# A change to a kernel

A Trainium2 kernel in raw Bass. Each change is traced through the code before it is run; then its result is given, and at the end why.

## The inputs

From the reference program:

~~~python
kernel_name = 'mk_sandwich_d1_jaxref_r8_5c4851'
_drawn_inputs = setup_inputs
def setup_inputs(seed: int=0):
    np.random.seed(seed)
    _w = jnp.asarray
    def _L0_attn_setup():
        import jax, jax.numpy as jnp
        import numpy as np
        B, L, IN_DIM = (4, 256, 128)
        H, D = (16, 64)
        OUT_DIM = 128
        key = jax.random.key(seed)
        k1, k2, k3 = jax.random.split(key, 3)
        inputs = jax.random.normal(k1, (B, L, IN_DIM), dtype=jnp.float32)
        W_qkv = jax.random.normal(k2, (IN_DIM, 3 * H * D), dtype=jnp.float32) * IN_DIM ** (-0.5)
        W_out = jax.random.normal(k3, (H * D, OUT_DIM), dtype=jnp.float32) * (H * D) ** (-0.5)
        return {'inputs': inputs, 'W_qkv': W_qkv, 'W_out': W_out}
    _L0_attn_in = _L0_attn_setup()
    def _L0_ffn_setup():
        import jax, jax.numpy as jnp
        import numpy as np
        D_MODEL = 128
        D_FF = 512
        N_EXPERTS = 8
        INIT_SCALE = 0.1
        def _trunc_normal(key, shape, std):
            return std * jax.random.truncated_normal(key, -2.0, 2.0, shape, dtype=jnp.float32)
        key = jax.random.key(seed)
        ks = jax.random.split(key, 5)
        x = jax.random.normal(ks[0], (4, 128, D_MODEL), dtype=jnp.float32)
        router_W = _trunc_normal(ks[1], (D_MODEL, N_EXPERTS), INIT_SCALE / np.sqrt(D_MODEL))
        router_b = jnp.zeros((N_EXPERTS,), dtype=jnp.float32)
        W1 = _trunc_normal(ks[2], (N_EXPERTS, D_MODEL, D_FF), INIT_SCALE / np.sqrt(D_MODEL))
        b1 = jnp.zeros((N_EXPERTS, D_FF), dtype=jnp.float32)
        W2 = _trunc_normal(ks[3], (N_EXPERTS, D_FF, D_MODEL), INIT_SCALE / np.sqrt(D_FF))
        b2 = jnp.zeros((N_EXPERTS, D_MODEL), dtype=jnp.float32)
        return {'x': x, 'router_W': router_W, 'router_b': router_b, 'W1': W1, 'b1': b1, 'W2': W2, 'b2': b2}
    _L0_ffn_in = _L0_ffn_setup()
    _d = {'L0_attn_inputs': _L0_attn_in['inputs'], 'L0_attn_W_qkv': _L0_attn_in['W_qkv'], 'L0_attn_W_out': _L0_attn_in['W_out'], 'L0_ffn_router_W': _L0_ffn_in['router_W'], 'L0_ffn_router_b': _L0_ffn_in['router_b'], 'L0_ffn_W1': _L0_ffn_in['W1'], 'L0_ffn_b1': _L0_ffn_in['b1'], 'L0_ffn_W2': _L0_ffn_in['W2'], 'L0_ffn_b2': _L0_ffn_in['b2']}
    _x0 = _d['L0_attn_inputs']
    _d['L0_attn_inputs'] = jax.random.normal(jax.random.fold_in(jax.random.key(seed), 1), (2, 1024, 128), dtype=_x0.dtype)
    del _x0
    return _d
def setup_inputs(seed=0):
    import zlib
    import numpy as np
    out = dict(_drawn_inputs(seed))
    spreads = {'L0_ffn_router_b': (0.0, 0.1), 'L0_ffn_b1': (0.0, 0.1), 'L0_ffn_b2': (0.0, 0.1)}
    factors = {}
    for name, (base, spread) in spreads.items():
        noise = np.random.default_rng([zlib.crc32(name.encode()), seed]).standard_normal(out[name].shape)
        drawn = base * np.exp(spread * noise) if base else spread * noise
        out[name] = jnp.asarray(drawn.astype(out[name].dtype))
    for name, factor in factors.items():
        out[name] = (out[name] * factor).astype(out[name].dtype)
    return out
~~~

## The kernel

This version passes the check below. Parts that the changes do not touch are left out, as marked.

~~~python
from contextlib import ExitStack
import concourse.bass as bass
from concourse import mybir
F32 = mybir.dt.float32
F32R = mybir.dt.float32r
BF16 = mybir.dt.bfloat16
F16 = mybir.dt.float16
ALU = mybir.AluOpType
ACT = mybir.ActivationFunctionType
AX_X = mybir.AxisListType.X
P = 128
EPS = 1e-5
# ... lines 13 to 49 left out
    first, mid, last = ring_uses(True, False), ring_uses(False, False), ring_uses(False, True)
# ... lines 51 to 55 left out
    for name, before, uses, at in (("pro", [], pro, 1), ("first", pro, first, 0), ("mid", back, mid, 0),
                                   ("last", back, last, 0), ("epi", last, epi, len(last))):
# ... lines 58 to 63 left out
def build(nc, x_d, wqkv_d, wout_d, rw_d, rb_d, w1_d, b1_d, w2_d, b2_d, out_d):
    B, L, D = x_d.shape
# ... lines 66 to 68 left out
    NE, _, F = w1_d.shape
    NT = B * L // P
    IT = L // P
    FT = F // P
    PW = (L + P) * IT // 2
    OFF = [(L + P) * j if j < IT // 2 else (L + P) * (IT - 1 - j) + P * (j + 1) for j in range(IT)]
    VC = DH + 1
    SCALE = DH ** -0.5
    assert B == 2 and IT == 8 and D == P and FT == 4 and NE == 8
    RING = ring_plan()
    with ExitStack() as ctx:
        def sb(name, shape, dt=F32):
            return ctx.enter_context(nc.sbuf_tensor(name, shape, dt))
        def sem(name):
            return ctx.enter_context(nc.semaphore(name))
# ... lines 84 to 90 stand in the diff
        mask_rows = sb("mask_rows", [P, 512])
        stats = sb("stats", [P, NT, 6])
        meanvar = sb("meanvar", [P, NT, 2])
        vareps = sb("vareps", [P, NT])
        std = sb("std", [P, NT])
        rstd = sb("rstd", [P, NT])
        s_x = sem("s_x")
        s_const = sem("s_const")
        s_pool = sem("s_pool")
        s_dve = sem("s_dve")
        s_var = sem("s_var")
# ... lines 102 to 119 left out
        s_exp = sem("s_exp")
        s_masked = sem("s_masked")
# ... lines 122 to 132 stand in the diff
                return main.enter_context(nc.sbuf_tensor(name, shape, dt))
            W = sbm("W", [P, 2, 3, P])
            wout = sbm("wout", [P, NPAIR * D])
# ... lines 136 to 138 left out
            K2 = sbm("K2", [P, 2, 2, L], F32R)
            q_lo = sbm("q_lo", [P, L], F32R)
# ... lines 141 to 146 stand in the diff
            mx = sbm("mx", [P, 2, IT])
            mh = sbm("mh", [IT, 2, P], F32R)
# ... lines 149 to 152 left out
            probs_hi = probs[:].bitcast(BF16).rearrange("p g (n t) -> p g n t", t=2)[:, :, :, 1]
# ... lines 154 to 169 left out
            def _(sp):
# ... lines 171 to 175 left out
                def stack_q(u, b):
                    sp.wait_ge(freed["Q"], 4 * u + 2)
                    for s in range(2):
                        (o0, o1), (t0, t1) = OWN[s], OTHER[s]
                        sp.dma_start(T1[t0:t1, b, s, :].bitcast(F32), q_lo[o0:o1, :].bitcast(F32)).then_inc(s_q_stacked, 16)
                        sp.dma_start(T2[o0:o1, b, s, :].bitcast(F32), T1[o0:o1, b, s, :].bitcast(F32)).then_inc(s_q_stacked, 16)
                def stack_k(u, b):
                    sp.wait_ge(freed["Q"], 4 * u + 4)
                    for s in range(2):
                        (o0, o1), (t0, t1) = OWN[s], OTHER[s]
                        sp.dma_start(K1[t0:t1, b, s, :].bitcast(F32), K1[o0:o1, b, s, :].bitcast(F32)).then_inc(s_k_stacked, 16)
                def max_rows(g, b, s):
                    t0 = OTHER[s][0]
                    for n, (part, ready) in enumerate(((mh, s_mh), (ml, freed["R"]))):
# ... lines 190 to 205 stand in the diff
                        b1 = (r // 2 + 1) % 2
                        if r in (0, 2) and (kind, i) == ("S", 0) and name != "last":
                            b = r // 2
                            sp.wait_ge(full["V"], 4 * p + 2 * b + 2)
                            sp.dma_start(W[:, b], w_slice(p + 1)).then_inc(w_loaded[b], 16)
                        if (kind, i) == ("Q", 1):
                            stack_q(u1, b1)
                        if (kind, i) == ("Q", 3):
                            stack_k(u1, b1)
                        if kind == "R":
                            max_rows(4 * p + r + 1, (r + 1) // 2 % 2, (r + 1) % 2)
                run_bodies(sp, body)
            @block.gpsimd
            def _(pool):
                n = [0]
                def link(ins):
                    n[0] += 1
                    ins.then_inc(s_pool, 1)
                    pool.wait_ge(s_pool, n[0])
                link(pool.memset(identf[:], 0.0))
                pool.affine_select(out=identf[:], in_=identf[:], compare_op=ALU.not_equal, fill=1.0, base=0,
                                   pattern=[[-1, P]], channel_multiplier=1).then_inc(s_const, 1)
                pool.memset(T2[:].bitcast(F32), 0.0).then_inc(s_const, 1)
                pool.memset(y_acc[:], 0.0).then_inc(s_const, 1)
                link(pool.memset(K2[:].bitcast(F32), 0.0))
                for s in range(2):
                    t0 = OTHER[s][0]
                    pool.memset(K2[t0:t0 + 2, :, s, :].bitcast(F32), 1.0).then_inc(s_const, 1)
# ... lines 234 to 239 stand in the diff
                def p_low(g, s, k):
                    pool.wait_ge(s_exp, NS * g + PIECES_UPTO[k])
                    pool.sem_inc(s_carry, 1)
                    if k == 0:
                        blocks = probs[:, s, :].rearrange("q (j c) -> q j c", c=L + P)[:, :, 0:P]
                    else:
                        blocks = probs[:, s, L // 2:].rearrange("q (j c) -> q j c", c=L)[:, :, L // 2:L // 2 + P]
                    pool.affine_select(out=blocks, in_=blocks, compare_op=ALU.is_ge, fill=0.0, base=0,
                                       pattern=[[0, 4], [1, P]], channel_multiplier=-1).then_inc(s_masked, 1)
# ... lines 249 to 253 left out
                def body(p, name):
                    for r, kind, i in stages(name):
                        if kind == "B":
                            p_low(4 * p + r, r % 2, 0)
                        if kind == "C":
                            p_low(4 * p + r - 1, (r - 1) % 2, 1)
# ... lines 260 to 262 left out
            def _(dve):
                n = [0]
                def link(ins):
                    n[0] += 1
                    ins.then_inc(s_dve, 1)
                    dve.wait_ge(s_dve, n[0])
# ... lines 269 to 272 left out
                for t in range(NT):
                    last = dve.bn_aggr(meanvar[:, t, :], stats[:, t, :])
                link(last)
                dve.tensor_scalar(vareps[:], meanvar[:, :, 1], EPS, None, ALU.add).then_inc(s_var, 1)
                dve.wait_ge(s_std, 1)
                link(dve.reciprocal(rstd[:], std[:]))
                for t in range(NT):
                    dve.tensor_scalar(xn[:, t, :], x_sb[:, t, :], meanvar[:, t, 0:1], rstd[:, t:t + 1],
                                      ALU.subtract, ALU.mult).then_inc(s_xn, 1)
# ... lines 282 to 289 stand in the diff
                    for s in range(2):
                        o0, o1 = OWN[s]
                        hi = (T1 if i < 2 else K1)[o0:o1, b, s, c:c + 512].bitcast(F32)
                        dst = q_lo[o0:o1, c:c + 512] if i < 2 else K2[o0:o1, b, s, c:c + 512]
                        last = dve.tensor_tensor(dst, ps_r[o0:o1, bank, :], hi, ALU.subtract)
# ... lines 295 to 320 left out
                def normalise(g, b, s, k, bank):
                    dve.wait_ge(full["O"], 2 * g + k + 1)
                    four = ps_r[:, bank, 0:4 * VC].rearrange("p (t c) -> p t c", t=4)
                    dve.reciprocal(rec[:, 4 * k:4 * k + 4], four[:, :, DH]).then_inc(s_rec, 1)
                    dve.wait_ge(s_rec, 2 * g + k + 1)
                    dve.tensor_tensor(o_sb[:, b, 4 * k:4 * k + 4, DH * s:DH * s + DH], four[:, :, 0:DH],
                                      rec[:, 4 * k:4 * k + 4].unsqueeze(2).to_broadcast([P, 4, DH]),
                                      ALU.mult).then_inc(freed["O"], 1)
# ... lines 329 to 397 left out
                def body(p, name):
                    for r, kind, i in stages(name):
                        g = 4 * p + r
                        u1, b1 = 2 * p + r // 2 + 1, (r // 2 + 1) % 2
                        bank = RING[name][(r, kind, i)][0] if kind in RING_KINDS else None
                        if kind == "S":
                            if i == 0 and not (name == "first" and r < 2):
                                act.wait_ge(full["O"], 2 * g - 2)
                            exps(g, r % 2, i)
                        if kind == "Q":
                            q_high(u1, b1, i, bank)
                        if kind == "V":
                            v_high(u1, b1, i, bank)
                        if kind == "T":
                            o_turned(u1 - 2, i, bank)
# ... lines 413 to 416 left out
            def _(pe):
# ... lines 418 to 453 left out
                def value_products(g, b, s, k, bank):
                    pe.wait_ge(s_plo, 8 * g + 4 * k + 4)
                    for e in range(4):
                        it = 4 * k + e
                        dst = ps_r[:, bank, VC * e:VC * e + VC]
                        for j in range(it + 1):
# ... lines 460 to 465 left out
                            last = pe.matmul(dst, lo, v_hi[:, b, j, s, 0:VC], start=False, stop=j == it,
                                             skip_group_check=True)
                    last.then_inc(full["O"], 1)
                def turn_outputs(u, b, c, bank):
                    pe.wait_ge(freed["O"], 4 * u + 2 + c + 1)
                    for t in range(4):
                        last = pe.transpose(ps_r[:, bank, P * t:P * t + P], o_sb[:, b, 4 * c + t, :], identf[:])
                    last.then_inc(full["T"], 1)
                def out_project(u, b, c, p, bank):
                    pe.wait_ge(freed["T"], 2 * u + c + 1)
                    for t in range(4):
# ... lines 477 to 483 stand in the diff
                                 ).then_inc(s_xt_full, 1)
# ... lines 485 to 534 left out
                for c in range(2):
                    bank, use = RING["epi"][(5, "T", c)]
                    wait_bank(use, NPAIR - 1)
                    turn_outputs(2 * NPAIR - 1, 1, c, bank)
# ... lines 539 to 558 stand in the diff
    ones_b = sb("ones_b", [P, P], BF16)
    before_b = sb("before_b", [P, P], BF16)
# ... lines 561 to 568 stand in the diff
    start = sb("start", [P, NE])
    place = sb("place", [P, NT, NE])
    slot_f = sb("slot_f", [P, NT])
    slot = sb("slot", [P, NT], mybir.dt.uint32)
    passed = sb("passed", [P, SLOTS, NE])
# ... lines 574 to 719 stand in the diff
                sh = 1 << k
# ... lines 721 to 853 stand in the diff
_OUTS = [((2, 1024, 128), 'float32')]
def kernel(**inputs):
# ... lines 856 to 861 left out
    for name in _INS:
        a = _np.ascontiguousarray(inputs[name])
        arrays[f"in_{name}_dram"] = a
        args.append(nc.dram_tensor(f"in_{name}_dram", a.shape, _mybir.dt.from_np(a.dtype), kind="ExternalInput").ap())
    for i, (shape, dtype) in enumerate(_OUTS):
        dt = _mybir.dt.from_np(_np.dtype(dtype))
        args.append(nc.dram_tensor(f"out_{i}_dram", shape, dt, kind="ExternalOutput").ap())
# ... lines 869 to 872 left out
~~~

## The check

Each version is built for the chip and then run in the instruction-level simulator with its race detector on. The run must end, and the outputs must be finite and agree with the reference within bounds. A version can fail by a data race, a semaphore race, a deadlock, NaN or inf, wrong values, a read of memory that it has not written, or a refusal by the build. The simulator fills memory that was never written with NaN and refuses most reads of bytes that still belong to an earlier tile.

## Change 1, to the kernel above

~~~diff
--- before.py
+++ after.py
@@ -84,7 +84,6 @@
         banks = ctx.enter_context(nc.psum_tensor("banks", [P, 8, 512], F32))
         ps_s, ps_m, ps_r = banks[:, 0:RING_S], banks[:, RING_S:RING_S + RING_M], banks[:, RING_S + RING_M:]
         x_sb = sb("x_sb", [P, NT, D])
-        xn = sb("xn", [P, NT, D])
         xnT = sb("xnT", [P, NT * P])
         y_acc = sb("y_acc", [P, NT, D])
         identf = sb("identf", [P, P])
@@ -122,11 +121,12 @@
         s_plo = sem("s_plo")
         s_rec = sem("s_rec")
         SLOTS = NT + NE
-        xs_d = nc.dram_tensor("xs_rows", [SLOTS * P, D], F32, kind="Internal").ap()
-        ys_d = nc.dram_tensor("ys_rows", [SLOTS * P, D], F32, kind="Internal").ap()
-        w1 = sb("w1", [P, NE, F])
-        s_zeroed = sem("s_zeroed")
-        s_w1 = sem("s_w1")
+        RW = 2 * D + 4
+        xs_d = nc.dram_tensor("xs_rows", [SLOTS * P, RW], F32, kind="Internal").ap()
+        blank = sb("blank", [P, RW])
+        weights = sb("weights", [P, NE, F + FT + D])
+        s_blank = sem("s_blank")
+        s_weights = sem("s_weights")
         main = ExitStack()
         with main:
             def sbm(name, shape, dt=F32):
@@ -141,6 +141,7 @@
             v_hi = sbm("v_hi", [P, 2, IT, 2, VC + 1], BF16)
             v_lo = sbm("v_lo", [P, 2, IT, 2, DH], F16)
             probs = sbm("probs", [P, 2, PW])
+            xn = probs[:, 0, 0:NT * D].rearrange("q (t d) -> q t d", d=D)
             probs_lo = sbm("probs_lo", [P, 2, PW], F16)
             junk = sbm("junk", [P, RING_M, 512], BF16)
             mx_half = sbm("mx_half", [P, 2, 2, IT])
@@ -190,16 +191,16 @@
                         sp.wait_ge(ready, g + 1)
                         sp.dma_start(T2[t0 + n:t0 + n + 1, b, s, :].bitcast(F32).rearrange(
                             "o (t i) -> o t i", i=P), part[:, s, :].bitcast(F32)).then_inc(s_m_rows, 16)
-                sp.wait_ge(s_const, 8)
-                xs_flat = xs_d.rearrange("(q k) d -> q (k d)", q=P)
-                for c0 in range(0, SLOTS * D, NT * D):
-                    c1 = min(SLOTS * D, c0 + NT * D)
-                    sp.dma_start(xs_flat[:, c0:c1], y_acc[:].rearrange("q t d -> q (t d)")[:, 0:c1 - c0]
-                                 ).then_inc(s_zeroed, 16)
                 stack_q(0, 0)
                 stack_k(0, 0)
                 max_rows(0, 0, 0)
-                sp.dma_start(w1[:], w1_d.rearrange("e r f -> r e f")).then_inc(s_w1, 16)
+                sp.wait_ge(s_const, 9)
+                sp.dma_start(xs_d.rearrange("(k q) c -> q k c", q=P),
+                             blank[:].unsqueeze(1).to_broadcast([P, SLOTS, RW])).then_inc(s_blank, 16)
+                sp.dma_start(weights[:, :, 0:F], w1_d.rearrange("e r f -> r e f")).then_inc(s_weights, 16)
+                sp.dma_start(weights[:, :, F + FT:], b2_d.partition_broadcast(P)).then_inc(s_weights, 16)
+                for f in range(FT):
+                    sp.dma_start(weights[:, :, F + f], b1_d.rearrange("e (f q) -> f q e", q=P)[f]).then_inc(s_weights, 16)
                 def body(p, name):
                     for r, kind, i in stages(name):
                         u1 = 2 * p + r // 2 + 1
@@ -234,6 +235,8 @@
                     pool.wait_ge(s_const, 4 + s)
                 pool.memset(mx_half[:], -3.0e38).then_inc(s_const, 1)
                 link(pool.memset(mask_rows[:], 0.0))
+                link(pool.memset(blank[:], 0.0))
+                pool.memset(blank[:, 2 * D + 1:2 * D + 2], float(NT * P)).then_inc(s_const, 1)
                 pool.affine_select(out=mask_rows[:, 512 - P:], in_=mask_rows[:, 512 - P:], compare_op=ALU.is_ge, fill=NEG,
                                    base=0, pattern=[[-1, P]], channel_multiplier=1).then_inc(s_const, 1)
                 pool.memset(v_hi[:, :, :, :, DH:], 1.0).then_inc(s_const, 1)
@@ -282,8 +285,7 @@
                 for c in range(0, 4):
                     dve.wait_ge(s_xt_full, 4 * c + 4)
                     dve.tensor_copy(xnT[:, 512 * c:512 * c + 512], banks[:, c, :]).then_inc(s_xt, 1)
-                dve.wait_ge(s_const, 8)
-                dve.wait_ge(s_zeroed, 32)
+                dve.wait_ge(s_const, 9)
                 def q_low(u, b, i, bank):
                     dve.wait_ge(s_hi, 4 * u + i + 1)
                     c = 512 * (i % 2)
@@ -477,7 +479,7 @@
                         last = pe.matmul(ps_r[:, bank, P * t:P * t + P], oT[:, c, P * t:P * t + P],
                                          wout[:, bass.ts(p, D)], start=True, stop=True)
                     last.then_inc(full["Y"], 1)
-                pe.wait_ge(s_const, 8)
+                pe.wait_ge(s_const, 9)
                 for t in range(NT):
                     pe.wait_ge(s_xn, t + 1)
                     pe.transpose(banks[:, t // 4, P * (t % 4):P * (t % 4) + P], xn[:, t, :], identf[:]
@@ -539,20 +541,31 @@
                     bank, use = RING["epi"][(5, "Y", c)]
                     wait_bank(use, NPAIR - 1)
                     out_project(2 * NPAIR - 1, 1, c, NPAIR - 1, bank)
-        moe(nc, ctx, sb, sem, x_sb, xn, xnT, y_acc, identf, stats, meanvar, vareps, std, rstd, banks,
-            rw_d, rb_d, w1, s_w1, b1_d, w2_d, b2_d, out_d, xs_d, ys_d, SLOTS, NT, D, NE, F, FT)
-def moe(nc, ctx, sb, sem, x_sb, xn, xnT, acc, identf, stats, meanvar, vareps, std, rstd, banks,
-        rw_d, rb_d, w1, s_w1, b1_d, w2_d, b2_d, out_d, xs_d, ys_d, SLOTS, NT, D, NE, F, FT):
+        moe(nc, ctx, sb, sem, x_sb, xnT, y_acc, identf, stats, meanvar, vareps, std, rstd, banks, rw_d, rb_d,
+            weights, s_weights, w2_d, out_d, xs_d, s_blank, SLOTS, NT, D, NE, F, FT)
+def moe(nc, ctx, sb, sem, x_sb, xnT, acc, identf, stats, meanvar, vareps, std, rstd, banks, rw_d, rb_d, weights,
+        s_weights, w2_d, out_d, xs_d, s_blank, SLOTS, NT, D, NE, F, FT):
     BODY = 4
-    ps_m, ps_r = banks[:, 4:6], banks[:, 6:8]
+    NB = SLOTS // BODY
     assert SLOTS % BODY == 0
     NC = NT // 4
+    RW = xs_d.shape[1]
+    AUX = RW - D
+    WW = F + FT + D
+    GATE, NUMBER, SHIFT = D, D + 1, D + 2
+    turned_bank, router_bank, rank_bank = 6, 7, 4
     w2 = sb("w2", [P, NE, FT, D])
-    b1_rows = sb("b1_rows", [P, NE, F])
-    b2_rows = sb("b2_rows", [P, NE, D])
     rw = sb("rw", [P, NE])
     rb = sb("rb", [P, NE])
+    rows = sb("rows", [P, NT, RW])
+    stats2 = sb("stats2", [P, NT, 6])
+    meanvar2 = sb("meanvar2", [P, NT, 2])
+    vareps2 = sb("vareps2", [P, NT])
+    std2 = sb("std2", [P, NT])
+    rstd2 = sb("rstd2", [P, NT])
+    offset2 = sb("offset2", [P, NT])
     logits = sb("logits", [P, NT, NE])
+    below = sb("below", [P, NT, NE])
     exps = sb("exps", [P, NT, NE])
     top1 = sb("top1", [P, NT, NE])
     top1_b = sb("top1_b", [P, NT * NE], BF16)
@@ -561,8 +574,8 @@
     falling = sb("falling", [P, NE])
     tile_no = sb("tile_no", [P, SLOTS])
     top_logit = sb("top_logit", [P, NT])
+    first_top = sb("first_top", [P, NT])
     den = sb("den", [P, NT])
-    ptop = sb("ptop", [P, NT])
     count_i = sb("count_i", [P, NE], mybir.dt.int32)
     tiles_i = sb("tiles_i", [P, NE], mybir.dt.int32)
     ends = sb("ends", [P, 4, NE + 4])
@@ -574,146 +587,164 @@
     expert_f = sb("expert_f", [P, SLOTS])
     expert = sb("expert", [P, SLOTS], mybir.dt.int32)
     xs = sb("xs", [P, BODY, D])
+    aux = sb("aux", [P, SLOTS, AUX])
     xsT = sb("xsT", [P, BODY * P])
-    h = sb("h", [P, BODY, F])
-    hT = sb("hT", [P, 2, F])
-    ys = sb("ys", [P, BODY, D])
+    w_now = sb("w_now", [P, BODY, WW])
+    hT = sb("hT", [P, BODY, F])
+    y = sb("y", [P, BODY, D])
+    y_stats = sb("y_stats", [P, BODY, 6])
+    y_meanvar = sb("y_meanvar", [P, BODY, 2])
+    y_var = sb("y_var", [P, 2, BODY])
+    eps = sb("eps", [P, 1])
+    y_std = sb("y_std", [P, BODY])
+    y_scale = sb("y_scale", [P, 2, BODY])
+    y_shift = sb("y_shift", [P, 2, BODY])
+    done_rows = sb("done_rows", [P, BODY, D])
+    number = sb("number", [P, BODY], mybir.dt.uint32)
     s_small = sem("s_small")
-    s_big = sem("s_big")
-    s_c2 = sem("s_c2")
-    s_cc = sem("s_cc")
-    s_d = sem("s_d")
+    s_w2 = sem("s_w2")
+    s_const2 = sem("s_const2")
+    s_chain = sem("s_chain")
+    s_chain2 = sem("s_chain2")
+    s_var1 = sem("s_var1")
+    s_std1 = sem("s_std1")
     s_var2 = sem("s_var2")
     s_std2 = sem("s_std2")
+    s_offset2 = sem("s_offset2")
     s_x2n = sem("s_x2n")
-    s_tr = sem("s_tr")
+    s_turned2 = sem("s_turned2")
     s_x2T = sem("s_x2T")
-    s_log = sem("s_log")
-    s_dif = sem("s_dif")
-    s_ex = sem("s_ex")
+    s_logits = sem("s_logits")
+    s_below = sem("s_below")
+    s_exps = sem("s_exps")
     s_top1 = sem("s_top1")
     s_rank = sem("s_rank")
     s_slot = sem("s_slot")
     s_expert = sem("s_expert")
     s_scattered = sem("s_scattered")
+    s_aux = sem("s_aux")
     s_xs = sem("s_xs")
     full_x = sem("full_x")
     s_xsT = sem("s_xsT")
+    s_w_now = sem("s_w_now")
     full_h = sem("full_h")
-    s_h = sem("s_h")
-    full_hT = sem("full_hT")
     s_hT = sem("s_hT")
     full_y = sem("full_y")
-    s_y = sem("s_y")
-    s_stored = sem("s_stored")
-    s_back = [sem(f"s_back{c}") for c in range(NC)]
-    s_res = sem("s_res")
-    s_out = sem("s_out")
-    ORDER = "A0 A1 A2 B0 A3 B1 X0 C0 B2 C1 B3 C2 C3".split()
-    NB = SLOTS // BODY
+    s_y_var = sem("s_y_var")
+    s_y_std = sem("s_y_std")
+    s_done = sem("s_done")
+    s_carry2 = sem("s_carry2")
+    s_put = sem("s_put")
     def run_bodies(eng, body):
-        with eng.Fori(0, NB - 1) as q:
-            body(q, False)
-        body(NB - 1, True)
+        body(0, True, False)
+        with eng.Fori(1, NB - 1) as q:
+            body(q, False, False)
+        body(NB - 1, False, True)
     with nc.Block() as block:
         @block.sync
         def _(sp):
             sp.dma_start(rw[:], rw_d).then_inc(s_small, 16)
             sp.dma_start(rb[:], rb_d.partition_broadcast(P)).then_inc(s_small, 16)
-            sp.dma_start(w2[:], w2_d.rearrange("e (f q) d -> q e f d", q=P)).then_inc(s_big, 16)
-            sp.dma_start(b1_rows[:], b1_d.partition_broadcast(P)).then_inc(s_big, 16)
-            sp.dma_start(b2_rows[:], b2_d.partition_broadcast(P)).then_inc(s_big, 16)
+            sp.dma_start(w2[:], w2_d.rearrange("e (f q) d -> q e f d", q=P)).then_inc(s_w2, 16)
             def fetch(q):
                 sp.dma_start(xs[:], xs_d.rearrange("(b k p) d -> b p k d", p=P, k=BODY)[bass.ds(q, 1)].rearrange(
-                    "b p k d -> p (b k) d")).then_inc(s_xs, 16)
-            def store(q):
-                sp.wait_ge(s_y, BODY * q + BODY)
-                sp.dma_start(ys_d.rearrange("(b k p) d -> b p k d", p=P, k=BODY)[bass.ds(q, 1)].rearrange(
-                    "b p k d -> p (b k) d"), ys[:]).then_inc(s_stored, 16)
+                    "b p k d -> p (b k) d")[:, :, 0:D]).then_inc(s_xs, 16)
             sp.wait_ge(s_scattered, 16 * NT)
             fetch(0)
+            sp.dma_start(aux[:], xs_d.rearrange("(k p) d -> p k d", p=P)[:, :, D:]).then_inc(s_aux, 16)
             sp.wait_ge(full_x, 1)
             fetch(1)
             with sp.Fori(0, NB - 2) as q:
                 sp.wait_ge(full_x, q + 2)
                 fetch(q + 2)
-                store(q)
-            for q in range(NB - 2, NB):
-                store(q)
-            for c in range(NC):
-                sp.wait_ge(s_res, c + 1)
-                sp.dma_start(out_d.rearrange("b (t p) d -> p (b t) d", p=P)[:, 4 * c:4 * c + 4, :],
-                             x_sb[:, 4 * c:4 * c + 4, :]).then_inc(s_out, 16)
-            sp.wait_ge(s_out, 16 * NC)
+            sp.wait_ge(s_put, 16 * SLOTS)
         @block.gpsimd
         def _(pool):
             pool.iota(falling[:], [[-1, NE]], base=NE, channel_multiplier=0,
-                      allow_small_or_imprecise_dtypes=True).then_inc(s_c2, 1)
+                      allow_small_or_imprecise_dtypes=True).then_inc(s_const2, 1)
             pool.iota(tile_no[:], [[1, SLOTS]], base=0, channel_multiplier=0,
-                      allow_small_or_imprecise_dtypes=True).then_inc(s_c2, 1)
-            pool.memset(ends[:], 0.0).then_inc(s_c2, 1)
-            pool.memset(ones_b[:], 1.0).then_inc(s_c2, 1)
-            pool.wait_ge(s_c2, 4)
+                      allow_small_or_imprecise_dtypes=True).then_inc(s_const2, 1)
+            pool.iota(rows[:, :, D + NUMBER], [[P, NT]], base=0, channel_multiplier=1,
+                      allow_small_or_imprecise_dtypes=True).then_inc(s_const2, 1)
+            pool.memset(ends[:], 0.0).then_inc(s_const2, 1)
+            pool.memset(rows[:, :, D + SHIFT + 1:], 0.0).then_inc(s_const2, 1)
+            pool.memset(eps[:], EPS).then_inc(s_const2, 1)
+            pool.memset(ones_b[:], 1.0).then_inc(s_const2, 1)
+            pool.wait_ge(s_const2, 7)
             pool.affine_select(out=before_b[:], in_=ones_b[:], compare_op=ALU.is_gt, fill=0.0, base=0,
-                               pattern=[[1, P]], channel_multiplier=-1).then_inc(s_c2, 1)
+                               pattern=[[1, P]], channel_multiplier=-1).then_inc(s_const2, 1)
+            pool.wait_ge(s_blank, 16)
             pool.wait_ge(s_slot, 1)
             for t in range(NT):
-                pool.indirect_dma_start(xs_d, bass.IndirectOffsetOnAxis(ap=slot[:, t:t + 1], axis=0), xn[:, t, :],
+                pool.indirect_dma_start(xs_d, bass.IndirectOffsetOnAxis(ap=slot[:, t:t + 1], axis=0), rows[:, t, :],
                                         None).then_inc(s_scattered, 16)
-            pool.wait_ge(s_stored, 16 * NB)
-            for t in range(NT):
-                pool.indirect_dma_start(acc[:, t, :], None, ys_d,
-                                        bass.IndirectOffsetOnAxis(ap=slot[:, t:t + 1], axis=0)
-                                        ).then_inc(s_back[t // 4], 16)
+            out_rows = out_d.rearrange("b l d -> (b l) d")
+            with pool.Fori(0, NB) as q:
+                pool.wait_ge(s_done, q + 1)
+                pool.sem_inc(s_carry2, 1)
+                for k in range(BODY):
+                    pool.indirect_dma_start(out_rows, bass.IndirectOffsetOnAxis(ap=number[:, k:k + 1], axis=0),
+                                            done_rows[:, k, :], None, bounds_check=NT * P - 1, oob_is_err=False
+                                            ).then_inc(s_put, 16)
         @block.vector
         def _(dve):
             n = [0]
             def link(ins):
                 n[0] += 1
-                ins.then_inc(s_d, 1)
-                dve.wait_ge(s_d, n[0])
-            def statistics(src, ts):
+                ins.then_inc(s_chain, 1)
+                dve.wait_ge(s_chain, n[0])
+            def variance(src, st, mv, ve, s_var, c):
+                ts = range(4 * c, 4 * c + 4)
                 for t in ts:
-                    last = dve.bn_stats(stats[:, t, :], src[:, t, :])
+                    last = dve.bn_stats(st[:, t, :], src(t))
                 link(last)
                 for t in ts:
-                    last = dve.bn_aggr(meanvar[:, t, :], stats[:, t, :])
+                    last = dve.bn_aggr(mv[:, t, :], st[:, t, :])
                 link(last)
-            def normalise(src, dst, k):
-                statistics(src, range(NT))
-                dve.tensor_scalar(vareps[:], meanvar[:, :, 1], EPS, None, ALU.add).then_inc(s_var2, 1)
-                dve.wait_ge(s_std2, k)
-                link(dve.reciprocal(rstd[:], std[:]))
-                for t in range(NT):
-                    last = dve.tensor_scalar(dst[:, t, :], src[:, t, :], meanvar[:, t, 0:1], rstd[:, t:t + 1],
-                                             ALU.subtract, ALU.mult)
-                return last
-            link(normalise(acc, xn, 1))
-            link(dve.tensor_tensor(x_sb[:], x_sb[:], xn[:], ALU.add))
-            normalise(x_sb, xn, 2).then_inc(s_x2n, 1)
+                dve.tensor_scalar(ve[:, 4 * c:4 * c + 4], mv[:, 4 * c:4 * c + 4, 1], EPS, None, ALU.add
+                                  ).then_inc(s_var, 1)
+            def first_norm(c):
+                ts = slice(4 * c, 4 * c + 4)
+                dve.wait_ge(s_std1, c + 1)
+                link(dve.reciprocal(rstd[:, ts], std[:, ts]))
+                for t in range(4 * c, 4 * c + 4):
+                    dve.scalar_tensor_tensor(rows[:, t, D:2 * D], acc[:, t, :], rstd[:, t:t + 1], x_sb[:, t, :],
+                                             ALU.mult, ALU.add)
+                link(dve.scalar_tensor_tensor(rows[:, ts, D + SHIFT], meanvar[:, ts, 0], -1.0, rstd[:, ts],
+                                              ALU.mult, ALU.mult))
+                variance(lambda t: rows[:, t, D:2 * D], stats2, meanvar2, vareps2, s_var2, c)
+            def second_norm(c):
+                ts = slice(4 * c, 4 * c + 4)
+                dve.wait_ge(s_std2, c + 1)
+                link(dve.reciprocal(rstd2[:, ts], std2[:, ts]))
+                dve.scalar_tensor_tensor(offset2[:, ts], meanvar2[:, ts, 0], -1.0, rstd2[:, ts], ALU.mult, ALU.mult
+                                         ).then_inc(s_offset2, 1)
             for c in range(NC):
-                dve.wait_ge(s_tr, c + 1)
+                variance(lambda t: acc[:, t, :], stats, meanvar, vareps, s_var1, c)
+            first_norm(0)
+            for c in range(1, NC):
+                first_norm(c)
+                second_norm(c - 1)
+            second_norm(NC - 1)
+            for c in range(NC):
+                dve.wait_ge(s_turned2, c + 1)
                 dve.tensor_copy(xnT[:, 512 * c:512 * c + 512], banks[:, c, :]).then_inc(s_x2T, 1)
-            dve.wait_ge(s_log, 1)
+            dve.wait_ge(s_logits, 1)
             dve.wait_ge(s_small, 32)
-            dve.wait_ge(s_c2, 5)
-            link(dve.tensor_tensor(logits[:], ps_r[:, 0, 0:NT * NE].rearrange("p (t e) -> p t e", e=NE),
+            dve.wait_ge(s_const2, 8)
+            def per_token(a):
+                return a.unsqueeze(2).to_broadcast([P, NT, NE])
+            link(dve.tensor_tensor(logits[:], banks[:, router_bank, 0:NT * NE].rearrange("p (t e) -> p t e", e=NE),
                                    rb[:].unsqueeze(1).to_broadcast([P, NT, NE]), ALU.add))
             link(dve.tensor_reduce(top_logit[:], logits[:], AX_X, ALU.max))
-            dve.tensor_tensor(logits[:], logits[:], top_logit[:].unsqueeze(2).to_broadcast([P, NT, NE]), ALU.subtract
-                              ).then_inc(s_dif, 1)
-            dve.wait_ge(s_dif, 1)
-            link(dve.tensor_scalar(top1[:], logits[:], 0.0, None, ALU.is_ge))
+            link(dve.tensor_tensor(top1[:], logits[:], per_token(top_logit[:]), ALU.is_ge))
             link(dve.tensor_tensor(top1[:], top1[:], falling[:].unsqueeze(1).to_broadcast([P, NT, NE]), ALU.mult))
-            link(dve.tensor_reduce(top_logit[:], top1[:], AX_X, ALU.max))
-            link(dve.tensor_tensor(top1[:], top1[:], top_logit[:].unsqueeze(2).to_broadcast([P, NT, NE]),
-                                   ALU.is_equal))
+            link(dve.tensor_reduce(first_top[:], top1[:], AX_X, ALU.max))
+            link(dve.tensor_tensor(top1[:], top1[:], per_token(first_top[:]), ALU.is_equal))
             dve.tensor_copy(top1_b[:], top1[:].rearrange("p t e -> p (t e)")).then_inc(s_top1, 1)
-            dve.wait_ge(s_ex, 1)
-            link(dve.tensor_reduce(den[:], exps[:], AX_X, ALU.add))
-            link(dve.reciprocal(ptop[:], den[:]))
+            dve.tensor_tensor(below[:], logits[:], per_token(top_logit[:]), ALU.subtract).then_inc(s_below, 1)
             dve.wait_ge(s_rank, 1)
-            link(dve.tensor_scalar(count_i[:], ps_m[:, 0, NT * NE:NT * NE + NE], float(P - 1), None, ALU.add))
+            link(dve.tensor_scalar(count_i[:], banks[:, rank_bank, NT * NE:NT * NE + NE], float(P - 1), None, ALU.add))
             link(dve.tensor_scalar(tiles_i[:], count_i[:], P.bit_length() - 1, None, ALU.logical_shift_right))
             link(dve.tensor_copy(ends[:, 0, 4:], tiles_i[:]))
             for k in range(3):
@@ -721,133 +752,184 @@
                 link(dve.tensor_tensor(ends[:, k + 1, 4:], ends[:, k, 4:], ends[:, k, 4 - sh:4 - sh + NE], ALU.add))
             end = ends[:, 3, 4:]
             link(dve.tensor_tensor(start[:], end, ends[:, 0, 4:], ALU.subtract))
-            link(dve.tensor_scalar(start[:], start[:], float(P), None, ALU.mult))
-            link(dve.tensor_tensor(place[:], ps_m[:, 0, 0:NT * NE].rearrange("p (t e) -> p t e", e=NE),
-                                   start[:].unsqueeze(1).to_broadcast([P, NT, NE]), ALU.add))
+            link(dve.scalar_tensor_tensor(place[:], start[:].unsqueeze(1).to_broadcast([P, NT, NE]), float(P),
+                                          banks[:, rank_bank, 0:NT * NE].rearrange("p (t e) -> p t e", e=NE),
+                                          ALU.mult, ALU.add))
             link(dve.tensor_tensor(place[:], place[:], top1[:], ALU.mult))
             link(dve.tensor_reduce(slot_f[:], place[:], AX_X, ALU.add))
+            dve.wait_ge(s_exps, 1)
+            link(dve.tensor_reduce(den[:], exps[:], AX_X, ALU.add))
+            dve.reciprocal(rows[:, :, D + GATE], den[:])
             dve.tensor_copy(slot[:], slot_f[:]).then_inc(s_slot, 1)
             link(dve.tensor_tensor(passed[:], tile_no[:].unsqueeze(2).to_broadcast([P, SLOTS, NE]),
                                    end.unsqueeze(1).to_broadcast([P, SLOTS, NE]), ALU.is_ge))
             link(dve.tensor_reduce(expert_f[:], passed[:], AX_X, ALU.add))
             dve.tensor_scalar(expert[:], expert_f[:], float(NE - 1), None, ALU.min).then_inc(s_expert, 1)
             dve.wait_ge(s_expert, 1)
-            dve.wait_ge(s_big, 48)
-            def body(q, last_body):
-                es = []
-                for word in ORDER:
-                    kind, k = word[0], int(word[1])
-                    if kind == "A":
-                        j = BODY * q + k
-                        e = dve.value_load(expert[0:1, bass.ds(j, 1)], min_val=0, max_val=NE - 1)
-                        es.append(e)
-                        dve.wait_ge(full_h, j + 1)
-                        dve.tensor_tensor(h[:, k, :], banks[:, k, :],
-                                          b1_rows[:, bass.ds(e, 1), :].rearrange("p e f -> p (e f)"), ALU.add
-                                          ).then_inc(s_h, 1)
-                dve.wait_ge(s_stored, 16 * q)
-                dve.wait_ge(full_y, q + 1)
+            dve.wait_ge(s_weights, 96)
+            def take_weights(j, k):
+                e = dve.value_load(expert[0:1, bass.ds(j, 1)], min_val=0, max_val=NE - 1)
+                dve.tensor_copy(w_now[:, k, :], weights[:, bass.ds(e, 1), :].rearrange("p e c -> p (e c)")
+                                ).then_inc(s_w_now, 1)
+            for k in range(BODY):
+                take_weights(k, k)
+            dve.wait_ge(s_aux, 16)
+            def finish(q, m):
+                gate, shift = aux_column(q, GATE), aux_column(q, SHIFT)
+                dve.wait_ge(s_y_std, q + 1)
+                at = m
+                dve.reciprocal(y_scale[:, 0, :], y_std[:]).then_inc(s_chain2, 1)
+                dve.wait_ge(s_chain2, at + 1)
+                dve.tensor_tensor(y_scale[:, 1, :], y_scale[:, 0, :], gate, ALU.mult).then_inc(s_chain2, 1)
+                dve.wait_ge(s_chain2, at + 2)
+                dve.tensor_tensor(y_shift[:, 0, :], y_meanvar[:, :, 0], y_scale[:, 1, :], ALU.mult).then_inc(s_chain2, 1)
+                dve.wait_ge(s_chain2, at + 3)
+                dve.tensor_tensor(y_shift[:, 1, :], shift, y_shift[:, 0, :], ALU.subtract).then_inc(s_chain2, 1)
+                dve.wait_ge(s_chain2, at + 4)
                 for k in range(BODY):
-                    dve.tensor_tensor(ys[:, k, :], ps_r[:, 1, P * k:P * k + P],
-                                      b2_rows[:, bass.ds(es[k], 1), :].rearrange("p e d -> p (e d)"), ALU.add
-                                      ).then_inc(s_y, 1)
+                    last = dve.tensor_scalar(y[:, k, :], y[:, k, :], y_scale[:, 1, k:k + 1], y_shift[:, 1, k:k + 1],
+                                             ALU.mult, ALU.add)
+                last.then_inc(s_chain2, 1)
+                dve.wait_ge(s_chain2, at + 5)
+                if not isinstance(q, int) or q > 0:
+                    dve.wait_ge(s_put, 16 * BODY * q)
+                dve.tensor_copy(number[:], aux_column(q, NUMBER)).then_inc(s_chain2, 1)
+                dve.wait_ge(s_chain2, at + 6)
+                dve.tensor_tensor(done_rows[:], y[:], aux_rows(q)[:, :, 0:D], ALU.add).then_inc(s_done, 1)
+                dve.wait_ge(s_done, q + 1)
+            def aux_rows(q):
+                return aux[:, bass.ds(q * BODY, BODY), :]
+            def aux_column(q, col):
+                return aux_rows(q)[:, :, col]
+            LINKS = 10
+            def body(q, first, last_body):
+                base = q * LINKS
+                if not first:
+                    finish(q - 1, base - LINKS + 4)
+                for k in range(BODY):
+                    j = BODY * q + k
+                    dve.wait_ge(full_y, j + 1)
+                    last = dve.tensor_tensor(y[:, k, :], banks[:, 2 + k, 0:D], w_now[:, k, F + FT:], ALU.add)
+                    if k == BODY - 1:
+                        last.then_inc(s_chain2, 1)
+                    if not last_body:
+                        dve.wait_ge(s_hT, j + 1)
+                        take_weights(j + BODY, k)
+                dve.wait_ge(s_chain2, base + 1)
+                for k in range(BODY):
+                    last = dve.bn_stats(y_stats[:, k, :], y[:, k, :])
+                last.then_inc(s_chain2, 1)
+                dve.wait_ge(s_chain2, base + 2)
+                for k in range(BODY):
+                    last = dve.bn_aggr(y_meanvar[:, k, :], y_stats[:, k, :])
+                last.then_inc(s_chain2, 1)
+                dve.wait_ge(s_chain2, base + 3)
+                dve.tensor_tensor(y_var[:, 0, :], y_meanvar[:, :, 1], aux_column(q, GATE), ALU.mult).then_inc(s_chain2, 1)
+                dve.wait_ge(s_chain2, base + 4)
+                dve.tensor_tensor(y_var[:, 1, :], y_var[:, 0, :], aux_column(q, GATE), ALU.mult).then_inc(s_y_var, 1)
             run_bodies(dve, body)
-            for c in range(NC):
-                ts = slice(4 * c, 4 * c + 4)
-                dve.wait_ge(s_back[c], 64)
-                statistics(acc, range(4 * c, 4 * c + 4))
-                link(dve.tensor_tensor(vareps[:, ts], meanvar[:, ts, 1], ptop[:, ts], ALU.mult))
-                link(dve.tensor_tensor(vareps[:, ts], vareps[:, ts], ptop[:, ts], ALU.mult))
-                link(dve.tensor_scalar(vareps[:, ts], vareps[:, ts], EPS, None, ALU.add))
-                dve.tensor_copy(den[:, ts], vareps[:, ts]).then_inc(s_var2, 1)
-                dve.wait_ge(s_std2, 3 + c)
-                link(dve.reciprocal(rstd[:, ts], std[:, ts]))
-                link(dve.tensor_tensor(rstd[:, ts], rstd[:, ts], ptop[:, ts], ALU.mult))
-                for t in range(4 * c, 4 * c + 4):
-                    last = dve.tensor_scalar(acc[:, t, :], acc[:, t, :], meanvar[:, t, 0:1], rstd[:, t:t + 1],
-                                             ALU.subtract, ALU.mult)
-                link(last)
-                dve.tensor_tensor(x_sb[:, ts, :], x_sb[:, ts, :], acc[:, ts, :], ALU.add).then_inc(s_res, 1)
+            finish(NB - 1, LINKS * (NB - 1) + 4)
         @block.scalar
         def _(act):
-            for k in range(2):
-                act.wait_ge(s_var2, k + 1)
-                act.activation(std[:], vareps[:], ACT.Sqrt).then_inc(s_std2, 1)
-            act.wait_ge(s_dif, 1)
-            act.activation(exps[:], logits[:], ACT.Exp).then_inc(s_ex, 1)
+            for c in range(NC):
+                act.wait_ge(s_var1, c + 1)
+                act.activation(std[:, 4 * c:4 * c + 4], vareps[:, 4 * c:4 * c + 4], ACT.Sqrt).then_inc(s_std1, 1)
+            def second_std(c):
+                act.wait_ge(s_var2, c + 1)
+                act.activation(std2[:, 4 * c:4 * c + 4], vareps2[:, 4 * c:4 * c + 4], ACT.Sqrt).then_inc(s_std2, 1)
+            second_std(0)
+            for c in range(NC):
+                if c + 1 < NC:
+                    second_std(c + 1)
+                act.wait_ge(s_offset2, c + 1)
+                for t in range(4 * c, 4 * c + 4):
+                    last = act.activation(rows[:, t, 0:D], rows[:, t, D:2 * D], ACT.Identity,
+                                          bias=offset2[:, t:t + 1], scale=rstd2[:, t:t + 1])
+                last.then_inc(s_x2n, 1)
+            act.wait_ge(s_below, 1)
+            act.activation(exps[:], below[:], ACT.Exp).then_inc(s_exps, 1)
             def turned():
-                act.activation(xsT[:], ps_r[:, 0, :], ACT.Copy).then_inc(s_xsT, 1)
+                act.activation(xsT[:], banks[:, turned_bank, :], ACT.Copy).then_inc(s_xsT, 1)
+            def root(q):
+                act.wait_ge(s_y_var, q + 1)
+                act.activation(y_std[:], y_var[:, 1, :], ACT.Sqrt, bias=eps[:]).then_inc(s_y_std, 1)
             act.wait_ge(full_x, 1)
             turned()
-            def body(q, last_body):
-                for word in ORDER:
-                    kind, k = word[0], int(word[1])
-                    if kind == "B":
-                        act.wait_ge(full_hT, BODY * q + k + 1)
-                        act.activation(hT[:, k % 2, :], ps_m[:, k % 2, :], ACT.Relu).then_inc(s_hT, 1)
-                    if kind == "X" and not last_body:
-                        act.wait_ge(full_x, q + 2)
-                        turned()
+            def body(q, first, last_body):
+                for k in range(BODY):
+                    act.wait_ge(full_h, BODY * q + k + 1)
+                    for f in range(FT):
+                        last = act.activation(hT[:, k, P * f:P * f + P], banks[:, k % 2, P * f:P * f + P], ACT.Relu,
+                                              bias=w_now[:, k, F + f:F + f + 1])
+                    last.then_inc(s_hT, 1)
+                    if k == 0 and not first:
+                        root(q - 1)
+                if not last_body:
+                    act.wait_ge(full_x, q + 2)
+                    turned()
             run_bodies(act, body)
-            for c in range(NC):
-                act.wait_ge(s_var2, 3 + c)
-                act.activation(std[:, 4 * c:4 * c + 4], den[:, 4 * c:4 * c + 4], ACT.Sqrt).then_inc(s_std2, 1)
+            root(NB - 1)
         @block.tensor
         def _(pe):
             pe.wait_ge(s_small, 32)
-            pe.wait_ge(s_x2n, 1)
+            for c in range(NC):
+                pe.wait_ge(s_x2n, c + 1)
+                for t in range(4 * c, 4 * c + 4):
+                    last = pe.transpose(banks[:, c, P * (t % 4):P * (t % 4) + P], rows[:, t, 0:D], identf[:])
+                last.then_inc(s_turned2, 1)
             for t in range(NT):
-                last = pe.transpose(banks[:, t // 4, P * (t % 4):P * (t % 4) + P], xn[:, t, :], identf[:])
-                if t % 4 == 3:
-                    last.then_inc(s_tr, 1)
-            for t in range(NT):
-                pe.wait_ge(s_x2T, t // 4 + 1)
-                last = pe.matmul(ps_r[:, 0, NE * t:NE * t + NE], xnT[:, P * t:P * t + P], rw[:], start=True, stop=True)
-            last.then_inc(s_log, 1)
+                if t % 4 == 0:
+                    pe.wait_ge(s_x2T, t // 4 + 1)
+                last = pe.matmul(banks[:, router_bank, NE * t:NE * t + NE], xnT[:, P * t:P * t + P], rw[:], start=True,
+                                 stop=True)
+            last.then_inc(s_logits, 1)
             pe.wait_ge(s_top1, 1)
-            pe.wait_ge(s_c2, 5)
-            pe.matmul(ps_m[:, 0, 0:NT * NE], before_b[:], top1_b[:], start=True, stop=False, skip_group_check=True)
+            pe.wait_ge(s_const2, 8)
+            pe.matmul(banks[:, rank_bank, 0:NT * NE], before_b[:], top1_b[:], start=True, stop=False,
+                      skip_group_check=True)
             for k in range(1, NT + 1):
-                last = pe.matmul(ps_m[:, 0, NE * k:NE * (NT + 1)], ones_b[:], top1_b[:, 0:NE * (NT + 1 - k)],
+                last = pe.matmul(banks[:, rank_bank, NE * k:NE * (NT + 1)], ones_b[:], top1_b[:, 0:NE * (NT + 1 - k)],
                                  start=False, stop=k == NT, skip_group_check=True)
             last.then_inc(s_rank, 1)
             def turn(q):
                 pe.wait_ge(s_xs, 16 * q + 16)
                 for k in range(BODY):
-                    last = pe.transpose(ps_r[:, 0, P * k:P * k + P], xs[:, k, :], identf[:])
+                    last = pe.transpose(banks[:, turned_bank, P * k:P * k + P], xs[:, k, :], identf[:])
                 last.then_inc(full_x, 1)
             pe.wait_ge(s_expert, 1)
-            pe.wait_ge(s_w1, 16)
-            pe.wait_ge(s_big, 48)
+            pe.wait_ge(s_w2, 16)
             turn(0)
-            def body(q, last_body):
-                es = []
-                for word in ORDER:
-                    kind, k = word[0], int(word[1])
+            def body(q, first, last_body):
+                def hidden(k):
                     j = BODY * q + k
-                    if kind == "A":
-                        e = pe.value_load(expert[0:1, bass.ds(j, 1)], min_val=0, max_val=NE - 1)
-                        es.append(e)
-                        if k == 0:
-                            pe.wait_ge(s_xsT, q + 1)
-                        pe.matmul(banks[:, k, :], xsT[:, P * k:P * k + P],
-                                  w1[:, bass.ds(e, 1), :].rearrange("p e f -> p (e f)"), start=True, stop=True
-                                  ).then_inc(full_h, 1)
-                    if kind == "B":
-                        pe.wait_ge(s_h, j + 1)
-                        for f in range(FT):
-                            last = pe.transpose(ps_m[:, k % 2, P * f:P * f + P], h[:, k, P * f:P * f + P], identf[:])
-                        last.then_inc(full_hT, 1)
-                    if kind == "X" and not last_body:
-                        turn(q + 1)
-                    if kind == "C":
-                        pe.wait_ge(s_hT, j + 1)
-                        for f in range(FT):
-                            last = pe.matmul(ps_r[:, 1, P * k:P * k + P], hT[:, k % 2, P * f:P * f + P],
-                                             w2[:, bass.ds(es[k], 1), f, :].rearrange("p e d -> p (e d)"),
-                                             start=f == 0, stop=f == FT - 1)
-                        if k == BODY - 1:
-                            last.then_inc(full_y, 1)
+                    pe.wait_ge(s_w_now, j + 1)
+                    if k == 0:
+                        pe.wait_ge(s_xsT, q + 1)
+                    if not (first and k < 2):
+                        pe.wait_ge(s_hT, j - 1)
+                    for f in range(FT):
+                        last = pe.matmul(banks[:, k % 2, P * f:P * f + P], w_now[:, k, P * f:P * f + P],
+                                         xsT[:, P * k:P * k + P], start=True, stop=True)
+                    last.then_inc(full_h, 1)
+                def outputs(k):
+                    j = BODY * q + k
+                    e = pe.value_load(expert[0:1, bass.ds(j, 1)], min_val=0, max_val=NE - 1)
+                    pe.wait_ge(s_hT, j + 1)
+                    for f in range(FT):
+                        last = pe.matmul(banks[:, 2 + k, 0:D], hT[:, k, P * f:P * f + P],
+                                         w2[:, bass.ds(e, 1), f, :].rearrange("p e d -> p (e d)"),
+                                         start=f == 0, stop=f == FT - 1)
+                    last.then_inc(full_y, 1)
+                hidden(0)
+                hidden(1)
+                outputs(0)
+                hidden(2)
+                outputs(1)
+                hidden(3)
+                if not last_body:
+                    turn(q + 1)
+                outputs(2)
+                outputs(3)
             run_bodies(pe, body)
 _INS = ['L0_attn_inputs', 'L0_attn_W_qkv', 'L0_attn_W_out', 'L0_ffn_router_W', 'L0_ffn_router_b', 'L0_ffn_W1',
         'L0_ffn_b1', 'L0_ffn_W2', 'L0_ffn_b2']
~~~

### Trace

1. The diff, in order.
- Persistent `xn` goes and becomes a view of `probs`.
- `xs_d` rows widen to RW=260. `ys_d` goes. `blank`, `weights`, `s_blank` and `s_weights` appear.
- SP loses the zeroing DMAs and gains a blank fill plus six weight DMAs. `wait_ge(s_const, 9)` moves after `max_rows(0, 0, 0)`.
- Pool adds one `s_const` increment. DVE and PE now wait for 9, and DVE drops its `s_zeroed` wait.
- `moe`: new `rows`, `aux`, `w_now`, `y`, `done_rows`, `number`. Norms go by chunks. The hidden layer is computed transposed in banks 0-1, with outputs in banks 2-5, turned tiles in bank 6, router in 7 and ranks in 4. Output goes by bounds-checked scatter.

2. `s_const`. Increments: identf 1, T2 2, y_acc 3, K2 4 and 5, mx_half 6, blank column 7, mask_rows 8, v_hi 9. `wait_ge(s_const, 4 + s)` precedes the new one, so its numbers hold. Full blank memset and column memset are separated by `link`.

3. Does moving SP's wait expose `stack_q(0, 0)`, which writes T2, to the T2 memset? It first waits `freed["Q"]` >= 2. The incrementing line is left out, but Q work follows PE's projections, and PE waits `s_const` 9 before its first transpose; DVE waits 9 before `q_low`. Closed by those waits. The removed `s_zeroed` wait guarded y_acc against being overwritten while it was read as a zero source; no DMA reads y_acc now.

4. `xn` in `probs[:, 0, 0:2048]`; PW = 1152*4 = 4608, so it fits. DVE writes it, PE transposes it under `s_xn`. Can `exps` overwrite it early? Scores come from PE after these transposes and after `xnT`. The Trainium skill states matmuls complete in program order, so a score completion covers the reads. The exact wait inside `exps` is left out, but the scores cannot exist sooner.

5. Weights. Widths 512+4+128 = 644. Increments: w1 16, b2 16, b1 4*16, total 96, matching `wait_ge(s_weights, 96)`. Column F+f on partition q holds b1[e, 128f+q], which is the per-partition bias for transposed hidden units. Columns 516..643 hold b2. All of `w_now` is copied from written bytes.

6. Row fields. 0:128 normalised, 128:256 raw, 256 gate, 257 number, 258 shift, 259 zero. Writers: ACT Identity; DVE stt; `reciprocal(rows[:, :, D + GATE], den[:])`; iota 128t+p; DVE stt; memset. Before the scatter: ACT's fields reach Pool through s_x2n, PE, s_turned2, DVE, s_slot. The gate is followed on strict-FIFO DVE by the copy that raises s_slot. Pool's own fields are behind `wait_ge(s_const2, 7)`, exactly seven increments; affine_select makes 8. Blank data is behind `s_blank` 16.

7. Is the algebra kept? x2 = acc*rstd + x - mean*rstd = raw + shift. Second norm ignores a per-row shift, so statistics of raw suffice. With p = 1/den, scale = p/sqrt(p²·var+eps); `y_shift[:, 1]` = shift - mean*scale; result y*scale + that + raw. Same value. `place` is now start*128 + rank instead of pre-scaled start. `top1` compares logits with their own maximum; `first_top` leaves `top_logit` intact for `below`.

8. Early norm ordering. DVE: four variances, first_norm(0), first_norm(1), second_norm(0), first_norm(2) and so on. ACT: std1 for 0..3, second_std(0), second_std(1), wait s_offset2 1, then second_std(2). second_std(1) needs s_var2 2, given before second_norm(0). The final trip has c+1 = 4 and skips. No cycle.

9. `s_chain2`. Body makes 4 (y, stats, aggr, y_var 0); finish makes 6. Body 0: waits 1..4. Body 1: finish(0, 4) waits 5..10, then base 10 gives 11..14. Body 4: finish starts at 34 and ends at 40, body waits 41..44. Body 5: finish at 44 ends 50, body ends 54; final finish at `10*5+4` = 54. Matches.

10. PSUM and `w_now` reuse. hidden j waits `s_hT` j-1: at j=2 this is 1, so ACT has read item 0 in bank 0; at j=4 it is 3, covering item 2. Bank 2+k at body q: hidden(k) waited `s_w_now` j+1, and that copy follows on DVE the read of item j-4 in the same bank. Bank 4's rank reads precede `s_w_now`. Bank 6: `turn(q+1)` follows the `s_xsT` q+1 wait. Overwriting `w_now[:, k]` waits `full_y` j+1 and `s_hT` j+1, covering PE and ACT; the b2 read is DVE's own earlier instruction. Last index: q=4, k=3 gives slot 23 of 24.

11. Does DVE's finish wait for ACT in a ring? finish(q-1) needs s_y_std q. ACT root(q-1) follows hidden 4q, which needs `s_w_now` 4q+1 from DVE body q-1 and `s_xsT` q+1 from ACT's previous body. Both lie earlier. SP fetches 0, 1, then 2..5 after full_x 2..5, only one unturned DMA on `xs` at a time. No ring.

12. hT[:, k] is rewritten after `full_h` of hidden(k) in body q, which PE issues after outputs(k) of q-1. xsT is rewritten after turn(q+1), issued after hidden(3). y_var is rewritten after s_y_std; y is rewritten after `s_done`.

13. Scatter. finish(q) waits `s_put` 64q with exactly 4q DMAs issued, since batch q awaits `s_done` q+1; the full count is needed. number and done_rows are therefore free. Padding rows carry number 2048 against bound 2047 and are dropped; real numbers are distinct, so every output row is written once. Their gate 0 gives sqrt(eps), finite. SP ends on 16*24.

14. Legality. place's stt has one PSUM input; matmuls write fp32 PSUM; GpSimd touches only SBUF and DRAM. b1 loads are element-sized descriptors (1024 each), slow but far below the limit. The main-phase SBUF shrinks: -8192 +1040 +4224 bytes. In moe, the large tiles total about 75 KiB over about 50 KiB, far inside the limit.

15. No fault was found. The riskiest access is the reuse of bank 2+k and `w_now[:, k]` across bodies, closed by `dve.wait_ge(s_hT, j + 1)` and `pe.wait_ge(s_w_now, j + 1)`. Remaining doubt is the builder's view of the single-element b1 DMA and the register-expression waits. The forecast is a pass.

Verdict before the run: it passes the check (chance of passing: 80 in 100).

### Result

The version was refused by the build.

~~~text
ValueError: Your last dimension for weights ap.ap=[[5152, 128], [644, 8]] isn't contiguous! This results in O(n) DMAs for 1 element each. Fix or silence with `dma_start(..., allow_slow_non_contiguous=True)` or `with nc.allow_non_contiguous_dma(reason=...)`, which add [1, 1] padding
  line 951, in kernel: build(nc, *args)
  line 170, in build: @block.sync
  line 203, in _: sp.dma_start(weights[:, :, F + f], b1_d.rearrange("e (f q) -> f q e", q=P)[f]).then_inc(s_weights, 16)
~~~

## Trying a fix

The message rejects `sp.dma_start(weights[:, :, F + f], ...)`. Its `[[5152, 128], [644, 8]]` belongs to the destination: a partition row holds 8*644 = 5152 elements, and the last dimension takes eight experts 644 apart. The source steps 512 between experts, so storing those columns together would leave that side non-contiguous. Change 1 added these four DMAs to put hidden units on partitions. Step 15 only doubted them. A repair must supply that turned layout from contiguous runs: load `b1_d` as 32 rows of 128, turn them on TensorE, and copy the result on VectorE before `take_weights`. Padding or the allow flag would keep the single-element runs. The other printed DMAs added by the change end in contiguous runs. The load total falls from 96 to 48.

~~~diff
--- before.py
+++ after.py
@@ -126,4 +126,5 @@
         blank = sb("blank", [P, RW])
         weights = sb("weights", [P, NE, F + FT + D])
+        b1_rows = sb("b1_rows", [NE * FT, P])
         s_blank = sem("s_blank")
         s_weights = sem("s_weights")
@@ -200,6 +201,5 @@
                 sp.dma_start(weights[:, :, 0:F], w1_d.rearrange("e r f -> r e f")).then_inc(s_weights, 16)
                 sp.dma_start(weights[:, :, F + FT:], b2_d.partition_broadcast(P)).then_inc(s_weights, 16)
-                for f in range(FT):
-                    sp.dma_start(weights[:, :, F + f], b1_d.rearrange("e (f q) -> f q e", q=P)[f]).then_inc(s_weights, 16)
+                sp.dma_start(b1_rows[:], b1_d.rearrange("e (f q) -> (e f) q", q=P)).then_inc(s_weights, 16)
                 def body(p, name):
                     for r, kind, i in stages(name):
@@ -543,7 +543,7 @@
                     out_project(2 * NPAIR - 1, 1, c, NPAIR - 1, bank)
         moe(nc, ctx, sb, sem, x_sb, xnT, y_acc, identf, stats, meanvar, vareps, std, rstd, banks, rw_d, rb_d,
-            weights, s_weights, w2_d, out_d, xs_d, s_blank, SLOTS, NT, D, NE, F, FT)
+            weights, b1_rows, s_weights, w2_d, out_d, xs_d, s_blank, SLOTS, NT, D, NE, F, FT)
 def moe(nc, ctx, sb, sem, x_sb, xnT, acc, identf, stats, meanvar, vareps, std, rstd, banks, rw_d, rb_d, weights,
-        s_weights, w2_d, out_d, xs_d, s_blank, SLOTS, NT, D, NE, F, FT):
+        b1_rows, s_weights, w2_d, out_d, xs_d, s_blank, SLOTS, NT, D, NE, F, FT):
     BODY = 4
     NB = SLOTS // BODY
@@ -767,5 +767,7 @@
             dve.tensor_scalar(expert[:], expert_f[:], float(NE - 1), None, ALU.min).then_inc(s_expert, 1)
             dve.wait_ge(s_expert, 1)
-            dve.wait_ge(s_weights, 96)
+            dve.wait_ge(s_weights, 48)
+            link(dve.tensor_copy(weights[:, :, F:F + FT],
+                                 banks[:, 5, 0:NE * FT].rearrange("q (e f) -> q e f", f=FT)))
             def take_weights(j, k):
                 e = dve.value_load(expert[0:1, bass.ds(j, 1)], min_val=0, max_val=NE - 1)
@@ -884,4 +886,6 @@
                                  stop=True)
             last.then_inc(s_logits, 1)
+            pe.wait_ge(s_weights, 48)
+            pe.matmul(banks[:, 5, 0:NE * FT], b1_rows[:], identf[0:NE * FT, 0:NE * FT], start=True, stop=True)
             pe.wait_ge(s_top1, 1)
             pe.wait_ge(s_const2, 8)
~~~

Both sides of the new DMA end in 128 contiguous elements. The identity product puts `b1[e, 128f+q]` at partition q, column 4e+f. The `s_rank` wait covers it through TensorE order; `link` orders the copy before `take_weights`. Bank 5 is next written by `outputs(3)`, after `s_w_now`. `b1_rows` takes 512 bytes per partition, less than change 1 freed. The main risk is a later fault in the large change, since the build stopped before reaching `moe`. Chance of passing: 68 in 100.

The patched version failed with a data race.

~~~text
RaceCondition: Single-core race (core 0)
WRITE(w_now) without proper synchronization with prior op READ(w_now) which is DVE instruction #1248, but this WRITE is only synchronized with DVE instructions through #1245.
Prior Instruction I-5196 : DVE TensorTensor wait:S[full_y]>=1 out=[dt.float32@y_set:[[512, 128], [1, 128]]] in=[dt.float32@banks_set+1024:[[4096, 128], [1, 128]], dt.float32@w_now_set+516:[[2576, 128], [1, 128]]] op=AluOpType.add 
Current Instruction I-5207 : DVE TensorCopy out=[dt.float32@w_now_set:[[2576, 128], [1, 644]]] in=[dt.float32@weights_set:R[DVE_tmp_5212][[5152, 128], [1, 644]]]  update:S[s_w_now]++1
~~~

### A second try, on top of the first

The first fault is gone: the build passed and the bias load is clean. The run shows a second fault that it hid. DVE #1248 is `dve.tensor_tensor(y[:, k, :], ...)`, reading the `b2` columns of `w_now` from offset 516; I-5207, in `take_weights(j + BODY, k)`, overwrites all 644 columns of that slot. Between them DVE waits only `s_hT`, which covers the ACT and PE readers but not DVE's own add. For k below 3 the add has no increment. Step 10 relied on the add being an earlier instruction of the same engine. A repair can signal each add and wait before the copy. The last slot has the same slip: its increment is waited on only after the copy. With four adds counted, the links are 4 + 3 in the body and 6 in `finish`, 13 per body, so every later count moves by three.

~~~diff
--- before.py
+++ after.py
@@ -804,32 +804,31 @@
             def aux_column(q, col):
                 return aux_rows(q)[:, :, col]
-            LINKS = 10
+            LINKS = 13
             def body(q, first, last_body):
                 base = q * LINKS
                 if not first:
-                    finish(q - 1, base - LINKS + 4)
+                    finish(q - 1, base - LINKS + 7)
                 for k in range(BODY):
                     j = BODY * q + k
                     dve.wait_ge(full_y, j + 1)
-                    last = dve.tensor_tensor(y[:, k, :], banks[:, 2 + k, 0:D], w_now[:, k, F + FT:], ALU.add)
-                    if k == BODY - 1:
-                        last.then_inc(s_chain2, 1)
+                    dve.tensor_tensor(y[:, k, :], banks[:, 2 + k, 0:D], w_now[:, k, F + FT:], ALU.add
+                                      ).then_inc(s_chain2, 1)
+                    dve.wait_ge(s_chain2, base + (k + 1))
                     if not last_body:
                         dve.wait_ge(s_hT, j + 1)
                         take_weights(j + BODY, k)
-                dve.wait_ge(s_chain2, base + 1)
                 for k in range(BODY):
                     last = dve.bn_stats(y_stats[:, k, :], y[:, k, :])
                 last.then_inc(s_chain2, 1)
-                dve.wait_ge(s_chain2, base + 2)
+                dve.wait_ge(s_chain2, base + 5)
                 for k in range(BODY):
                     last = dve.bn_aggr(y_meanvar[:, k, :], y_stats[:, k, :])
                 last.then_inc(s_chain2, 1)
-                dve.wait_ge(s_chain2, base + 3)
+                dve.wait_ge(s_chain2, base + 6)
                 dve.tensor_tensor(y_var[:, 0, :], y_meanvar[:, :, 1], aux_column(q, GATE), ALU.mult).then_inc(s_chain2, 1)
-                dve.wait_ge(s_chain2, base + 4)
+                dve.wait_ge(s_chain2, base + 7)
                 dve.tensor_tensor(y_var[:, 1, :], y_var[:, 0, :], aux_column(q, GATE), ALU.mult).then_inc(s_y_var, 1)
             run_bodies(dve, body)
-            finish(NB - 1, LINKS * (NB - 1) + 4)
+            finish(NB - 1, LINKS * (NB - 1) + 7)
         @block.scalar
         def _(act):
~~~

Each add now completes before its `w_now` slot is overwritten. Body 0 ends at 7; body 1 starts with `finish(0, 7)`, reaches 13 and then uses base 13. The final `finish` starts at 72, after five bodies of 13 and seven links. Waits on DVE's own earlier increments add no ring. Other reused tiles, such as `y_var`, `y_scale`, `y` and `done_rows`, already have waits. What remains is risk from later parts of the large change, including the scatter, not yet checked by a finished run. Chance of passing: 80 in 100.

The patched version passed the check.

The pass confirms the turned bias load and the per-slot links together, values included; neither hunk was passed alone, and the patched version was not run on a chip. The patch cures both faults. It gives up the direct load of `b1` into `weights` and DVE's freedom to start `take_weights(j + BODY, k)` before its add is signalled. In the last body, which takes no weights, the waits after the first three adds order more than is needed. The printed code shows no other place to mend.

## Why change 1 failed

The rule that decides the refusal is in the message; the Trainium skill's DMA page adds that a strided last dimension lowers to one descriptor per element and should be rearranged. Before the change, `b1_d.partition_broadcast(P)` filled rows that are contiguous on both sides, and the bias was added along those rows, so no turned layout was needed.

The second fault falls under another rule, which the run gives: the check wants a DVE write ordered by a wait or an explicit drain after a DVE read of the same bytes, and earlier program order does not count. In `body` DVE read `w_now[:, k, F + FT:]` and then overwrote the slot, with only `dve.wait_ge(s_hT, j + 1)` between, which follows ACT and not that add. Before the change the expert's row was read in place from `b2_rows`, which the loop never rewrote, so there was nothing to order.

On a chip. The build refuses this version, so no program exists and nothing reaches a chip.

The trace in hindsight. Step 14 went wrong. It noted "element-sized descriptors (1024 each), slow but far below the limit", so the pattern had been seen, but it was tested only against the descriptor count. It was assumed that a slow DMA is an accepted one. Step 5 checked where b1[e, 128f+q] lands and never wrote out the step of the last dimension; `weights[:, :, F + f]` with row width 644 gives that step directly. Step 15 then left the builder's view of this DMA as remaining doubt under a forecast of a pass.

Step 10 also went wrong, and the second run shows it. It let `take_weights(j + BODY, k)` overwrite the slot because the b2 read is "DVE's own earlier instruction", and quoted no rule for that order. Step 15 named this very reuse as the riskiest access and closed it with waits on `s_hT` and `s_w_now`, neither of which tells DVE that its own add is done.

The recount of `s_chain2` in step 9 holds for the failing version; the patched version counts 13 per body.

To carry over. When a change adds a DMA that picks one column of a wider tile or transposes through `rearrange`, write out the last dimension's step and count on both sides. If the step is above 1 over a count above 1 and neither the allow flag nor `nc.allow_non_contiguous_dma` covers the call, expect this builder to refuse it in a raw Bass kernel like this one; here a count of eight was enough. When an engine overwrites bytes that it read itself, look for a semaphore wait that covers that read, as for any other reader.
